# A change to a kernel

A Trainium2 kernel in Tile for eight cores. Each change is traced through the code before it is run; then its result is given, and at the end why.

## The inputs

From the reference program:

~~~python
kernel_name = 'mk_adj_resnorm_d2_adj_r2_5b0937'
~~~

The reference program's inputs, by name, type and shape, before any split over the cores:

~~~text
x: bfloat16 [16, 512, 128]
adj: bfloat16 [512, 512]
L0_gnn_W1: bfloat16 [256, 128]
L0_gnn_b1: bfloat16 [256]
L0_gnn_g1: bfloat16 [256]
L0_gnn_be1: bfloat16 [256]
L0_gnn_W2: bfloat16 [128, 256]
L0_gnn_b2: bfloat16 [128]
L0_gnn_g2: bfloat16 [128]
L0_gnn_be2: bfloat16 [128]
L1_gnn_alpha_train: bfloat16 [512]
L1_gnn_w: bfloat16 [128, 128]
L1_gnn_d: bfloat16 [128]
L1_gnn_fc_in_w: bfloat16 [128, 128]
L1_gnn_fc_in_b: bfloat16 [128]
~~~

## The kernel

This version passes the check below.

~~~python
import concourse.bass as bass
import concourse.tile as tile
from concourse import mybir
from concourse.kernels.custom_comms.operand import DstId, get_peer_info, remote_transfer
from concourse.libnrt import ArmIdentity
from math import comb
BF = mybir.dt.bfloat16
F32 = mybir.dt.float32
ALU = mybir.AluOpType
ACT = mybir.ActivationFunctionType
AX = mybir.AxisListType
EPS = 1e-5
DT = 0.125
SH = 0.125
GROUPS = [list(range(8))]
BY_LOGICAL = {ArmIdentity(k, n=128).logical: ArmIdentity(k, n=128).pa for k in range(128)}
def input_shard_spec():
    return {"x": (("core_a", "core_b", "hbm"), None, None)}
def kernel(tc, ins, outs):
    nc = tc.nc
    out = outs[0]
    V, S, P, T = nc.vector, nc.scalar, nc.gpsimd, nc.tensor
    with tc.sbuf_pool(name="c", bufs=1) as sb, tc.psum_pool(name="pm", bufs=8) as pm:
        def st(shape, dt, name):
            return sb.tile(shape, dt, name=name)
        def bank(nm, dt=F32):
            return pm.tile([128, 512 if dt == F32 else 1024], dt, name=nm, tag="bank")
        wn = st([128, 128], BF, "wn")
        vec = st([8, 128], BF, "vec")
        al = st([128, 4], BF, "al")
        A = st([128, 4, 512], BF, "A")
        X = st([128, 2, 512], BF, "X")
        w1n = st([128, 2, 128], BF, "w1n")
        w2n = st([128, 256], BF, "w2n")
        fcw = st([128, 128], BF, "fcw")
        ident = st([128, 128], BF, "ident")
        ident2 = st([128, 128], BF, "ident2")
        dI = st([128, 128], BF, "dI")
        ones = st([128, 128], BF, "ones")
        mones = st([128, 1], BF, "mones")
        Cb = st([128, 128], BF, "Cb")
        ex1 = st([128, 2, 3], F32, "ex1")
        ex2 = st([128, 3], F32, "ex2")
        ev1 = st([128, 8, 6], F32, "ev1")
        ev2 = st([128, 8, 3], F32, "ev2")
        GX2 = st([128, 8, 4, 64], BF, "GX2")
        GX3 = st([128, 8, 4, 64], BF, "GX3")
        G3 = st([128, 4, 512], BF, "G3")
        every = [st([128, 8, 512], BF, f"every{b}") for b in range(2)]
        pid = nc.tensor.partition_id()
        coefs = sorted({comb(k, j) for k in range(8) for j in range(k + 1)})
        sid = {c: st([128, 128], BF, f"sid{c}") for c in coefs + [9]}
        fcs = {c: st([128, 128], BF, f"fcs{c}") for c in sorted({comb(8, j) for j in range(9)})}
        with tc.collective(replica_groups=GROUPS, shared_outs=[ev1[:], ev2[:], GX2[:], GX3[:], every[0][:], every[1][:]], sems=10) as cc, \
                tc.manual_schedule():
            S.preload_act_table_set("natural_log_exp_and_others")
            adj = ins["adj"].rearrange("(p k) m -> p k m", k=4)
            nc.sync.dma_start(A[:, 0:2, :], adj[:, 0:2, :])
            nc.scalar.dma_start(A[:, 2:4, :], adj[:, 2:4, :])
            nc.sync.dma_start(X[:], ins["x"].rearrange("b (p k) d -> p b (k d)", k=4))
            nc.sync.dma_start(w1n[:], ins["L0_gnn_W1"].rearrange("(c p) d -> p c d", c=2))
            nc.sync.dma_start(al[:], ins["L1_gnn_alpha_train"].rearrange("(p k) -> p k", k=4))
            nc.sync.dma_start(wn[:], ins["L1_gnn_w"][:, :])
            nc.sync.dma_start(vec[4:5, :], ins["L1_gnn_d"][:].unsqueeze(0))
            nc.sync.dma_start(vec[0:2, :], ins["L0_gnn_g1"].rearrange("(c p) -> c p", c=2))
            nc.sync.dma_start(vec[2:4, :], ins["L0_gnn_be1"].rearrange("(c p) -> c p", c=2))
            nc.sync.dma_start(vec[5:6, :], ins["L1_gnn_fc_in_b"][:].unsqueeze(0))
            nc.sync.dma_start(vec[6:7, :], ins["L0_gnn_g2"][:].unsqueeze(0))
            nc.sync.dma_start(vec[7:8, :], ins["L0_gnn_be2"][:].unsqueeze(0))
            V.memset(ones[:], 1.0)
            V.memset(mones[:], -1.0)
            V.memset(ex1[:], 1.0)
            V.memset(ex2[:], 1.0)
            eps = st([128, 1], F32, "eps")
            V.memset(eps[:], EPS)
            shb = st([128, 1], F32, "shb")
            V.memset(shb[:], SH)
            P.affine_select(out=ident[:], in_=ones[:], compare_op=ALU.is_equal, fill=0.0, base=0,
                            pattern=[[-1, 128]], channel_multiplier=1)
            nc.gpsimd.dma_start(fcw[:], ins["L1_gnn_fc_in_w"][:, :])
            nc.gpsimd.dma_start(w2n[:], ins["L0_gnn_W2"][:, :])
            wide = ones[:].unsqueeze(1).to_broadcast([128, 4, 128])
            def warm(n, nm, half=False):
                wb = bank(nm)
                for _ in range(n):
                    T.matmul(wb[:], lhsT=ones[:], rhs=wide, start=True, stop=True)
                if half:
                    T.matmul(wb[:, 0:256], lhsT=ones[:], rhs=wide[:, 0:2, :], start=True, stop=True)
            warm(5, "w0", True)
            A4 = A[:].rearrange("p k (q j) -> p k j q", j=4)
            rs = st([128, 4], F32, "rs")
            junkA = st([128, 512], BF, "junkA")
            Ad = st([128, 4, 128], BF, "Ad")
            dps = bank("dps")
            ats = [bank(f"at{j}", BF) for j in range(4)]
            V.tensor_scalar(Cb[:], ident[:], 1.0 / 128, None, ALU.subtract)
            V.tensor_scalar(dI[:], ident[:], -1.0, None, ALU.mult)
            V.tensor_scalar(ident2[:], ident[:], 2.0, None, ALU.mult)
            sl = list(sid)
            for c in sl[:10]:
                V.tensor_scalar(sid[c][:], Cb[:], DT * c, None, ALU.mult)
            for k in range(4):
                P.affine_select(out=Ad[:, k, :], in_=A4[:, k, k, :], compare_op=ALU.is_equal, fill=0.0, base=0,
                                pattern=[[-1, 128]], channel_multiplier=1)
                if k % 2 == 0:
                    S.activation(junkA[:], A[:, k, :], ACT.Copy, accum_out=rs[:, k:k + 1])
                else:
                    V.tensor_reduce(rs[:, k:k + 1], A[:, k, :], AX.X, ALU.add)
            first = [True]
            def colsum(k):
                for j in range(4):
                    T.matmul(dps[:, j:j + 1], lhsT=A4[:, k, j, :], rhs=ones[:, 0:1], start=first[0], stop=False,
                             skip_group_check=True)
                    first[0] = False
            def tposeA(j, k):
                T.transpose(ats[j][:, k * 128:(k + 1) * 128], A4[:, k, j, :], ident[:])
            for k in range(2):
                colsum(k)
                for j in range(4):
                    tposeA(j, k)
            for k in range(2, 4):
                colsum(k)
            for j in range(4):
                T.matmul(dps[:, j:j + 1], lhsT=Ad[:, j, :], rhs=mones[:], start=False, stop=True, skip_group_check=True)
            for j in range(4):
                for k in range(2, 4):
                    tposeA(j, k)
            deg = st([128, 4], F32, "deg")
            dinv = st([128, 4], F32, "dinv")
            V.scalar_tensor_tensor(deg[:], dps[:, 0:4], 1.0, rs[:, 0:4], ALU.add, ALU.add)
            S.activation(deg[:], deg[:], ACT.Ln)
            S.activation(dinv[:], deg[:], ACT.Exp, scale=-0.5)
            AT = st([128, 4, 512], BF, "AT")
            for j in range(3):
                S.copy(AT[:, j, :], ats[j][:, 0:512])
            ab = st([128, 4], F32, "ab")
            S.activation(ab[:], al[:], ACT.Exp, scale=-1.0)
            Xs = st([128, 2, 4, 128], BF, "Xs")
            Xv = X[:].rearrange("p b (k d) -> p b k d", k=4)
            dR = st([128, 4, 128], BF, "dR")
            for k in range(4):
                V.tensor_scalar(Xs[:, 0, k, :], Xv[:, 0, k, :], dinv[:, k:k + 1], None, ALU.mult)
            for k in range(4):
                V.tensor_scalar(dR[:, k, :], ident[:], dinv[:, k:k + 1], None, ALU.mult)
            V.tensor_copy(AT[:, 3, :], ats[3][:, 0:512])
            V.tensor_scalar(ab[:], ab[:], 1.0, 2.0 / DT, ALU.add, ALU.mult)
            for k in range(2):
                P.tensor_scalar(Xs[:, 1, k, :], Xv[:, 1, k, :], dinv[:, k:k + 1], None, ALU.mult)
            V.tensor_scalar(Xs[:, 1, 2, :], Xv[:, 1, 2, :], dinv[:, 2:3], None, ALU.mult)
            V.reciprocal(ab[:], ab[:])
            V.tensor_scalar(Xs[:, 1, 3, :], Xv[:, 1, 3, :], dinv[:, 3:4], None, ALU.mult)
            G = st([128, 4, 512], BF, "G")
            G4 = G[:].rearrange("p k (q j) -> p k j q", j=4)
            for k in range(4):
                P.tensor_tensor(A4[:, k, k, :], A4[:, k, k, :], ident[:], ALU.subtract)
            P.tensor_scalar(G[:, 3, :], A[:, 3, :], ab[:, 3:4], None, ALU.mult)
            drow = st([128, 512], F32, "drow")
            aggT = st([128, 2, 512], BF, "aggT")
            wT = st([128, 128], BF, "wT")
            w1T = st([128, 256], BF, "w1T")
            tp = bank("tp", BF)
            T.transpose(tp[:, 256:384], w1n[:, 0, :], ident[:])
            T.transpose(tp[:, 384:512], w1n[:, 1, :], ident[:])
            T.transpose(tp[:, 0:128], wn[:], ident[:])
            agg = [bank("agg0")]
            def agg_id(b):
                for j in range(4):
                    T.matmul(agg[b][:, j * 128:(j + 1) * 128], lhsT=Xs[:, b, j, :], rhs=ident[:],
                             start=(j == 0), stop=False, skip_group_check=True)
            def agg_mm(b, j):
                T.matmul(agg[b][:], lhsT=Xs[:, b, j, :], rhs=AT[:, j, :], start=False, stop=(j == 3), skip_group_check=True)
            agg_id(0)
            for j in range(2):
                agg_mm(0, j)
            drp = bank("drp")
            T.matmul(drp[:], lhsT=ones[:], rhs=dR[:].rearrange("p k q -> p (k q)"), start=True, stop=True)
            for j in range(2, 4):
                agg_mm(0, j)
            S.copy(drow[:], drp[:])
            S.copy(w1T[:], tp[:, 256:512])
            for k in (0, 1):
                S.activation(G[:, k, :], A[:, k, :], ACT.Copy, scale=ab[:, k:k + 1])
            asum = st([128, 2], F32, "asum")
            ahl = st([128, 2], BF, "ahl")
            def scale_agg(b):
                V.tensor_tensor_reduce(aggT[:, b, :], agg[b][:], drow[:], 1.0, 0.0, ALU.mult, ALU.add, asum[:, b:b + 1])
            fm = st([128, 1], F32, "fm")
            fb = st([128, 1], F32, "fb")
            V.tensor_reduce(fm[:], fcw[:], AX.X, ALU.add)
            scale_agg(0)
            V.tensor_scalar(G[:, 2, :], A[:, 2, :], ab[:, 2:3], None, ALU.mult)
            agg.append(bank("agg1"))
            agg_id(1)
            for j in range(4):
                agg_mm(1, j)
            tv = bank("tv", BF)
            T.transpose(tv[:, 0:8], vec[:], ident[0:8, 0:8])
            T.transpose(tv[:, 512:640], w2n[:, 0:128], ident[:])
            T.transpose(tv[:, 640:768], w2n[:, 128:256], ident[:])
            h1 = {}
            bs = st([128, 2, 2, 6], F32, "bs")
            def do_w1(b):
                for c in range(2):
                    h1[c, b] = bank(f"h1{c}{b}")
                    T.matmul(h1[c, b][:], lhsT=w1T[:, c * 128:(c + 1) * 128], rhs=aggT[:, b, :], start=True, stop=True)
            do_w1(0)
            scale_agg(1)
            vc = st([128, 8], F32, "vc")
            V.tensor_copy(vc[:], tv[:, 0:8])
            ssq = st([128, 2], F32, "ssq")
            junk1 = st([128, 512], BF, "junk1")
            S.activation(junk1[:], h1[0, 0][:], ACT.Square, scale=1.0 / 32, accum_out=ssq[:, 0:1])
            V.tensor_tensor(asum[:, 0:1], asum[:, 0:1], asum[:, 1:2], ALU.add)
            V.bn_stats(bs[:, 1, 0, :], h1[1, 0][:])
            do_w1(1)
            V.tensor_copy(ahl[:, 0:1], asum[:, 0:1])
            V.tensor_tensor(ahl[:, 1:2], asum[:, 0:1], ahl[:, 0:1], ALU.subtract)
            smp = bank("smp")
            T.matmul(smp[:, 0:1], lhsT=w1T[:, 0:128], rhs=ahl[:, 0:1], start=True, stop=False)
            T.matmul(smp[:, 0:1], lhsT=w1T[:, 0:128], rhs=ahl[:, 1:2], start=False, stop=True)
            S.activation(junk1[:], h1[0, 1][:], ACT.Square, scale=1.0 / 32, accum_out=ssq[:, 1:2])
            xtp = bank("xtp", BF)
            for b in range(2):
                for k in range(4):
                    T.transpose(xtp[:, b * 512 + k * 128:b * 512 + (k + 1) * 128], Xv[:, b, k, :], ident[:])
            V.bn_stats(bs[:, 1, 1, :], h1[1, 1][:])
            m2 = st([128, 1], F32, "m2")
            V.tensor_scalar(ex1[:, 0, 1:2], smp[:, 0:1], 1.0 / 1024, None, ALU.mult)
            V.tensor_tensor(m2[:], ex1[:, 0, 1:2], ex1[:, 0, 1:2], ALU.mult)
            V.bn_aggr(ex1[:, 1, 1:3], bs[:, 1].rearrange("p b s -> p (b s)"))
            V.scalar_tensor_tensor(ex1[:, 0, 2:3], ssq[:, 0:1], ssq[:, 1:2], m2[:], ALU.add, ALU.subtract)
            inc1 = cc.remote_dma_broadcast_einops(ev1[:], ex1[:].rearrange("p c s -> p (c s)"),
                                                  remote_sem=cc.sems[0], repeat="R p f -> S p R f")
            cc.wait_inc(cc.sems[0], inc1, acquire=[ev1[:]])
            hs = st([128, 2, 2, 512], BF, "hs")
            for b in range(2):
                S.activation(hs[:, 0, b, :], h1[0, b][:], ACT.Copy, scale=vc[:, 0:1])
            V.tensor_scalar(hs[:, 1, 0, :], h1[1, 0][:], vc[:, 1:2], None, ALU.mult)
            S.activation(hs[:, 1, 1, :], h1[1, 1][:], ACT.Copy, scale=vc[:, 1:2])
            V.tensor_copy(wT[:], tp[:, 0:128])
            dc = st([128, 1], F32, "dc")
            V.tensor_scalar(dc[:], vc[:, 4:5], 0.0, 1.0, ALU.max, ALU.min)
            wTd = st([128, 128], BF, "wTd")
            V.tensor_scalar(wTd[:], wT[:], dc[:], None, ALU.mult)
            xT = st([128, 2, 512], BF, "xT")
            w2T = st([128, 256], BF, "w2T")
            S.copy(w2T[:], tv[:, 512:768])
            GT = st([128, 4, 512], BF, "GT")
            gs = st([128, 2, 4, 64], BF, "gs")
            gts = [bank(f"gt{h}", BF) for h in range(2)]
            for h in range(2):
                for jj in range(2):
                    for k in range(4):
                        o = jj * 512 + k * 128
                        T.transpose(gts[h][:, o:o + 128], G4[:, k, h * 2 + jj, :], ident[:])
            wp = bank("wp")
            T.matmul(wp[:, 0:128], lhsT=wT[:], rhs=wTd[:], start=True, stop=False)
            T.matmul(wp[:, 0:128], lhsT=ident[:], rhs=dI[:], start=False, stop=True)
            D = st([128, 128], BF, "D")
            S.copy(GT[:, 0:2, :].rearrange("p j n -> p (j n)"), gts[0][:])
            V.tensor_copy(GT[:, 2:4, :].rearrange("p j n -> p (j n)"), gts[1][:])
            warm(2, "w3")
            Pq = st([128, 10, 128], BF, "Pq")
            D2 = st([128, 128], BF, "D2")
            def Pk(k):
                return Pq[:, k if k < 4 else k + 1, :]
            P.tensor_copy(Pk(0), Cb[:])
            P.tensor_scalar(fb[:], vc[:, 5:6], 1.0 / SH, None, ALU.mult)
            P.tensor_tensor(fm[:], fb[:], fm[:], ALU.subtract)
            P.tensor_scalar(fm[:], fm[:], 1.0 / 128, None, ALU.mult)
            for c in fcs:
                P.tensor_scalar(fcs[c][:], fcw[:], fm[:], float(c), ALU.add, ALU.mult)
            for c in sl[10:]:
                P.tensor_scalar(sid[c][:], Cb[:], DT * c, None, ALU.mult)
            def gpow(i):
                gp = bank(f"gp{i}")
                for j in range(4):
                    for k in range(4):
                        rhs = GT[:, k, bass.ds(pid * 64, 64)] if i == 0 else gs[:, 0, k, :]
                        T.matmul(gp[:, j * 64:(j + 1) * 64], lhsT=G4[:, k, j, :], rhs=rhs, start=(k == 0), stop=(k == 3))
                return gp
            S.activation(D[:], wp[:, 0:128], ACT.Copy, scale=DT)
            gp0 = gpow(0)
            p1 = wp
            T.matmul(p1[:, 128:256], lhsT=ident[:], rhs=Cb[:], start=True, stop=False, skip_group_check=True)
            T.matmul(p1[:, 128:256], lhsT=D[:], rhs=Cb[:], start=False, stop=True, skip_group_check=True)
            T.matmul(p1[:, 256:384], lhsT=ident2[:], rhs=D[:], start=False, stop=False, skip_group_check=True)
            T.matmul(p1[:, 256:384], lhsT=D[:], rhs=D[:], start=False, stop=True, skip_group_check=True)
            mv1 = st([128, 2, 2], F32, "mv1")
            sd1 = st([128, 2], F32, "sd1")
            rs1 = st([128, 2], F32, "rs1")
            mg1 = st([128, 2], F32, "mg1")
            u1 = st([128, 2], F32, "u1")
            for c in range(2):
                V.bn_aggr(mv1[:, c, :], ev1[:, :, 3 * c:3 * c + 3])
            S.activation(rs1[:], mv1[:, :, 1], ACT.Ln, bias=eps[:])
            V.tensor_tensor(mg1[:], mv1[:, :, 0], vc[:, 0:2], ALU.mult)
            S.activation(sd1[:], rs1[:], ACT.Exp, scale=0.5)
            S.activation(rs1[:], rs1[:], ACT.Exp, scale=-0.5)
            for c in range(2):
                V.scalar_tensor_tensor(u1[:, c:c + 1], sd1[:, c:c + 1], vc[:, 2 + c:3 + c], mg1[:, c:c + 1], ALU.mult, ALU.subtract)
            hT = st([128, 2, 2, 512], BF, "hT")
            w2s = st([128, 256], BF, "w2s")
            o2 = {}
            bs2 = st([128, 2, 6], F32, "bs2")
            def relu(c, b):
                V.tensor_scalar(hT[:, c, b, :], hs[:, c, b, :], u1[:, c:c + 1], 0.0, ALU.add, ALU.max)
            def do_w2(b):
                o2[b] = bank(f"o2{b}")
                for c in (0, 1):
                    T.matmul(o2[b][:], lhsT=w2s[:, c * 128:(c + 1) * 128], rhs=hT[:, c, b, :], start=(c == 0), stop=(c == 1))
            for c in range(2):
                S.activation(w2s[:, c * 128:(c + 1) * 128], w2T[:, c * 128:(c + 1) * 128], ACT.Copy, scale=rs1[:, c:c + 1])
            relu(0, 0)
            relu(1, 0)
            relu(1, 1)
            relu(0, 1)
            do_w2(0)
            do_w2(1)
            S.copy(Pk(1), p1[:, 128:256])
            S.copy(D2[:], p1[:, 256:384])
            S.copy(gs[:, 0, :, :].rearrange("p j c -> p (j c)"), gp0[:, 0:256])
            S.activation(xT[:].rearrange("p b n -> p (b n)"), xtp[:], ACT.Identity, bias=vc[:, 7:8])
            p2 = bank("p2")
            T.matmul(p2[:, 0:256], lhsT=ident[:], rhs=Pq[:, 0:2, :], start=True, stop=False, skip_group_check=True)
            T.matmul(p2[:, 0:256], lhsT=D2[:], rhs=Pq[:, 0:2, :], start=False, stop=True, skip_group_check=True)
            T.matmul(p2[:, 256:384], lhsT=ident2[:], rhs=D2[:], start=False, stop=False, skip_group_check=True)
            T.matmul(p2[:, 256:384], lhsT=D2[:], rhs=D2[:], start=False, stop=True, skip_group_check=True)
            S.copy(Pq[:, 2:5, :].rearrange("p k e -> p (k e)"), p2[:, 0:384])
            gp1 = gpow(1)
            S.copy(gs[:, 1, :, :].rearrange("p j c -> p (j c)"), gp1[:, 0:256])
            p3 = bank("p3")
            p3o = p3[:].rearrange("p (k e) -> p k e", k=4)
            T.matmul(p3o, lhsT=ident[:], rhs=Pq[:, 0:4, :], start=True, stop=False)
            T.matmul(p3o, lhsT=Pq[:, 4, :], rhs=Pq[:, 0:4, :], start=False, stop=True)
            S.copy(Pq[:, 5:9, :].rearrange("p k e -> p (k e)"), p3[:])
            V.bn_stats(bs2[:, 0, :], o2[0][:])
            V.bn_stats(bs2[:, 1, :], o2[1][:])
            V.bn_aggr(ex2[:, 1:3], bs2[:].rearrange("p b s -> p (b s)"))
            inc2 = cc.remote_dma_broadcast_einops(ev2[:], ex2[:], remote_sem=cc.sems[1], repeat="R p f -> S p R f")
            cc.wait_inc(cc.sems[1], inc2, acquire=[ev2[:]])
            incg2 = cc.remote_dma_broadcast_einops(GX2[:].rearrange("p r j c -> p r (j c)"), gs[:, 0].rearrange("p j c -> p (j c)"),
                                                   remote_sem=cc.sems[2], repeat="R p f -> S p R f")
            cc.wait_inc(cc.sems[2], incg2, acquire=[GX2[:]])
            incg3 = cc.remote_dma_broadcast_einops(GX3[:].rearrange("p r j c -> p r (j c)"), gs[:, 1].rearrange("p j c -> p (j c)"),
                                                   remote_sem=cc.sems[3], repeat="R p f -> S p R f")
            cc.wait_inc(cc.sems[3], incg3, acquire=[GX3[:]])
            os2 = st([128, 2, 512], BF, "os2")
            for b in range(2):
                V.tensor_scalar(os2[:, b, :], o2[b][:], vc[:, 6:7], None, ALU.mult)
            z = {}
            for b in range(2):
                for h in range(2):
                    z[b, h] = bank(f"z{b}{h}")
            for b in range(2):
                for k in range(4):
                    T.matmul(z[b, k // 2][:, (k % 2) * 128:(k % 2 + 1) * 128], lhsT=xT[:, b, k * 128:(k + 1) * 128], rhs=Cb[:],
                             start=(k % 2 == 0), stop=False, skip_group_check=True)
            M = st([128, 9, 128], BF, "M")
            def do_M(i, jjs=range(3), mp=None):
                mp = mp or bank(f"mp{i}")
                for jj in jjs:
                    j = 3 * i + jj
                    o = mp[:, jj * 128:(jj + 1) * 128]
                    T.matmul(o, lhsT=fcs[comb(8, j)][:], rhs=Pk(8 - j), start=(jj == jjs[0] and len(jjs) > 1), stop=(j == 8), skip_group_check=True)
                    for q in range(0, 8 - j):
                        cq = comb(q + j, j)
                        if j == 0 and q == 0:
                            cq = 9
                        T.matmul(o, lhsT=sid[cq][:], rhs=Pk(q), start=False, stop=(q == 7 - j), skip_group_check=True)
                return mp
            def evac_M(i, mp):
                V.tensor_copy(M[:, 3 * i:3 * i + 3, :].rearrange("p j e -> p (j e)"), mp[:, 0:384])
            mp2 = do_M(2)
            p4 = bank("p4")
            T.matmul(p4[:, 0:128], lhsT=ident[:], rhs=Pk(4), start=True, stop=False)
            T.matmul(p4[:, 0:128], lhsT=Pq[:, 4, :], rhs=Pk(4), start=False, stop=True)
            mp1 = do_M(1)
            mv2 = st([128, 2], F32, "mv2")
            s2 = st([128, 1], F32, "s2")
            mg2 = st([128, 1], F32, "mg2")
            V.bn_aggr(mv2[:], ev2[:])
            V.tensor_tensor(mg2[:], mv2[:, 0:1], vc[:, 6:7], ALU.mult)
            S.activation(s2[:], mv2[:, 1:2], ACT.Ln, bias=eps[:])
            S.activation(s2[:], s2[:], ACT.Exp, scale=-0.5)
            S.copy(Pk(8), p4[:, 0:128])
            oT = st([128, 2, 512], BF, "oT")
            for b in range(2):
                V.tensor_scalar(oT[:, b, :], os2[:, b, :], mg2[:], s2[:], ALU.subtract, ALU.mult)
            S.copy(M[:, 6:9, :].rearrange("p j e -> p (j e)"), mp2[:, 0:384])
            def do_z(b):
                for k in range(4):
                    T.matmul(z[b, k // 2][:, (k % 2) * 128:(k % 2 + 1) * 128], lhsT=oT[:, b, k * 128:(k + 1) * 128], rhs=Cb[:],
                             start=False, stop=True, skip_group_check=True)
            def ln_stats(zd, za, ss, b6, ja):
                nd, na = len(zd), len(za)
                for g in range(max(nd, na)):
                    if g < nd:
                        V.bn_stats(b6[:, g, :], zd[g])
                    if g < na:
                        S.activation(ja[:], za[g], ACT.Square, scale=128 ** -0.5, accum_out=ss[:, nd + g, 1:2])
                for g in range(nd):
                    V.bn_aggr(ss[:, g, :], b6[:, g, :])
            def layernorm(zd, za, dst, shift, nm):
                nd, na = len(zd), len(za)
                ss = st([128, nd + na, 2], F32, f"ss{nm}")
                b6 = st([128, nd, 6], F32, f"b6{nm}")
                ja = st([128, 128], BF, f"ja{nm}")
                ln_stats(zd, za, ss, b6, ja)
                S.activation(ss[:, :, 1], ss[:, :, 1], ACT.Ln, bias=eps[:])
                S.activation(ss[:, :, 1], ss[:, :, 1], ACT.Exp, scale=-0.5)
                for g in range(max(nd, na)):
                    if g < nd:
                        V.tensor_scalar(dst(g), zd[g], ss[:, g, 1:2], shift, ALU.mult, ALU.add)
                    if g < na:
                        S.activation(dst(nd + g), za[g], ACT.Copy, bias=shift, scale=ss[:, nd + g, 1:2])
            def blk(t, i):
                return t[:, i * 128:(i + 1) * 128]
            y = st([128, 2, 4, 128], BF, "y")
            do_z(0)
            do_z(1)
            mp0 = do_M(0, (2, 1))
            for b in range(2):
                layernorm([blk(z[b, 0], 0), blk(z[b, 0], 1)], [blk(z[b, 1], 0), blk(z[b, 1], 1)],
                          lambda g: y[:, b, g, :], SH, f"a{b}")
            for j in range(4):
                P.tensor_copy(G3[:, j, :].rearrange("p (r c) -> p r c", r=8), GX3[:, :, j, :])
            U = st([128, 3, 2, 512], BF, "U")
            def do_u(i, b):
                up = bank(f"u{i}{b}")
                for j in range(4):
                    rhs = GT[:, j, :] if i == 1 else GX2[:, :, j, :]
                    T.matmul(up[:], lhsT=y[:, b, j, :], rhs=rhs, start=(j == 0), stop=(j == 3))
                if i == 1:
                    V.tensor_copy(U[:, i, b, :], up[:])
                else:
                    S.copy(U[:, i, b, :], up[:])
            def do_yT(b):
                yp = bank(f"yp{b}", BF)
                for k in range(4):
                    T.transpose(yp[:, k * 128:(k + 1) * 128], y[:, b, k, :], ident[:])
                V.tensor_copy(U[:, 0, b, :], yp[:, 0:512])
            Zp = {}
            Zs = {}
            def reg(stage, b, k):
                if (stage, b) == (0, 1):
                    return blk(Zp[stage, b, k], 0)
                return blk(Zp[stage, b, k // 2], k % 2)
            def do_m(stage, b, ks=range(4), ii=range(3)):
                own = (stage, b) == (0, 1)
                for k in ks:
                    if ii[0] == 0 and (own or k % 2 == 0):
                        Zp[stage, b, k if own else k // 2] = bank(f"Z{stage}{b}{k}")
                for i in ii:
                    for k in ks:
                        T.matmul(reg(stage, b, k), lhsT=U[:, i, b, k * 128:(k + 1) * 128], rhs=M[:, 3 * stage + i, :],
                                 start=((own or k % 2 == 0) and i == 0), stop=(stage == 2 and i == 2), skip_group_check=True)
            def do_app(stage, b, ks=range(4)):
                for k in ks:
                    for j in range(4):
                        T.matmul(reg(stage, b, k), lhsT=G3[:, j, k * 128:(k + 1) * 128], rhs=Zs[stage + 1, b][:, j, :], start=False, stop=(j == 3),
                                 skip_group_check=True)
            def evac(stage, b):
                zs = Zs[stage, b] = st([128, 4, 128], BF, f"Zs{stage}{b}")
                V.tensor_copy(zs[:, 0:2, :].rearrange("p k e -> p (k e)"), Zp[stage, b, 0][:, 0:256])
                S.copy(zs[:, 2:4, :].rearrange("p k e -> p (k e)"), Zp[stage, b, 1][:, 0:256])
            o_sb = [st([128, 4, 128], BF, f"o_sb{b}") for b in range(2)]
            ov = out.rearrange("(r b) (p k) d -> p r b (k d)", b=2, k=4)
            def gather(b, pieces):
                flat = o_sb[b][:].rearrange("p k d -> p (k d)")
                parts = [(1, 4), (4, 8)]
                for arm in tc.SwitchCoreId([mybir.EngineType.Pool, mybir.EngineType.SP], n=128):
                    r = arm.logical % 8
                    pa0 = BY_LOGICAL[arm.logical - r]
                    for lo, hi, *sems in pieces:
                        for (q0, q1), sem in zip(parts, sems):
                            if q0 <= r < q1:
                                cc.remote_dma_fused([remote_transfer(
                                    dst_ids=[DstId(rid=pa0.rid, pnc=pa0.pnc)], dma_engine_mask=get_peer_info(arm.pa, pa0).peer_dma_mask,
                                    remote_sem=cc.sems[sem].sem, src=flat[:, lo:hi], dst=every[b][:, r, lo:hi])])
                    if r == 0:
                        for lo, hi, *sems in pieces:
                            for (q0, q1), sem in zip(parts, sems):
                                total = sum(bin(get_peer_info(BY_LOGICAL[arm.logical + q], pa0).peer_dma_mask).count("1") for q in range(q0, q1))
                                cc.wait_inc(cc.sems[sem], total, acquire=[every[b][:, q0:q1, lo:hi]], expected_ns=1500)
                                nc.sync.dma_start(ov[:, q0:q1, b, lo:hi], every[b][:, q0:q1, lo:hi])
            do_u(1, 0)
            do_yT(0)
            do_M(0, (0,), mp0)
            do_u(2, 0)
            evac_M(1, mp1)
            do_u(1, 1)
            do_m(2, 0)
            evac(2, 0)
            do_yT(1)
            evac_M(0, mp0)
            do_m(1, 0)
            do_app(1, 0)
            evac(1, 0)
            do_m(0, 0)
            do_app(0, 0)
            ss0 = st([128, 4, 2], F32, "ss0")
            b60 = st([128, 2, 6], F32, "b60")
            ja0 = st([128, 128], BF, "ja0")
            ln_stats([reg(0, 0, 0), reg(0, 0, 1)], [reg(0, 0, 2), reg(0, 0, 3)], ss0, b60, ja0)
            S.activation(ss0[:, :, 1], ss0[:, :, 1], ACT.Ln, bias=eps[:])
            S.activation(ss0[:, :, 1], ss0[:, :, 1], ACT.Exp, scale=-0.5)
            do_u(2, 1)
            for k in range(2):
                V.tensor_scalar(o_sb[0][:, k, :], reg(0, 0, k), ss0[:, k, 1:2], None, ALU.mult)
                S.activation(o_sb[0][:, k + 2, :], reg(0, 0, k + 2), ACT.Copy, scale=ss0[:, k + 2, 1:2])
            nc.sync.dma_start(ov[:, 0, 0, :], o_sb[0][:].rearrange("p k d -> p (k d)"))
            gather(0, [(0, 512, 4, 5)])
            do_m(2, 1, ii=(0, 1))
            do_m(1, 1, ii=(0, 1))
            do_m(2, 1, ii=(2,))
            evac(2, 1)
            do_m(1, 1, ii=(2,))
            do_m(0, 1, ii=(0,))
            do_app(1, 1)
            evac(1, 1)
            do_m(0, 1, ii=(1, 2))
            do_app(0, 1)
            ssf = st([128, 4, 2], F32, "ssf")
            b6f = st([128, 4, 6], F32, "b6f")
            def f_std(h):
                sv = ssf[:, 2 * h:2 * h + 2, 1]
                S.activation(sv, sv, ACT.Ln, bias=eps[:])
                S.activation(sv, sv, ACT.Exp, scale=-0.5)
            def f_norm(k):
                if k % 2 == 0:
                    V.tensor_scalar(o_sb[1][:, k, :], reg(0, 1, k), ssf[:, k, 1:2], None, ALU.mult)
                else:
                    S.activation(o_sb[1][:, k, :], reg(0, 1, k), ACT.Copy, scale=ssf[:, k, 1:2])
            V.bn_stats(b6f[:, 0, :], reg(0, 1, 0))
            S.activation(ja0[:], reg(0, 1, 1), ACT.Square, scale=128 ** -0.5, accum_out=ssf[:, 1, 1:2])
            V.bn_aggr(ssf[:, 0, :], b6f[:, 0, :])
            f_std(0)
            for k in (2, 3):
                V.bn_stats(b6f[:, k, :], reg(0, 1, k))
            f_norm(0)
            f_norm(1)
            for k in (2, 3):
                V.bn_aggr(ssf[:, k, :], b6f[:, k, :])
            f_std(1)
            f_norm(2)
            f_norm(3)
            nc.sync.dma_start(ov[:, 0, 1, :], o_sb[1][:].rearrange("p k d -> p (k d)"))
            gather(1, [(0, 256, 6, 7), (256, 512, 8, 9)])
~~~

## The check

Each version is built for the chip and then run in the instruction-level simulator with its race detector on. The run must end, and the outputs must be finite and agree with the reference within bounds. A version can fail by a data race, a semaphore race, a deadlock, NaN or inf, wrong values, a read of memory that it has not written, or a refusal by the build. The simulator fills memory that was never written with NaN and refuses most reads of bytes that still belong to an earlier tile. Tile gives a tile its slot at its first write; tiles of one tag take their slots in the order in which the code first writes them, while other ready work may be reordered; a deadlock over slots is found when the kernel is built.

## Change 1, to the kernel above

~~~diff
--- before.py
+++ after.py
@@ -131,29 +131,31 @@
             S.activation(deg[:], deg[:], ACT.Ln)
             S.activation(dinv[:], deg[:], ACT.Exp, scale=-0.5)
             AT = st([128, 4, 512], BF, "AT")
-            for j in range(3):
-                S.copy(AT[:, j, :], ats[j][:, 0:512])
             ab = st([128, 4], F32, "ab")
-            S.activation(ab[:], al[:], ACT.Exp, scale=-1.0)
             Xs = st([128, 2, 4, 128], BF, "Xs")
             Xv = X[:].rearrange("p b (k d) -> p b k d", k=4)
             dR = st([128, 4, 128], BF, "dR")
-            for k in range(4):
-                V.tensor_scalar(Xs[:, 0, k, :], Xv[:, 0, k, :], dinv[:, k:k + 1], None, ALU.mult)
-            for k in range(4):
+            def xs(E, b, k):
+                E.tensor_scalar(Xs[:, b, k, :], Xv[:, b, k, :], dinv[:, k:k + 1], None, ALU.mult)
+            V.tensor_copy(AT[:, 0, :], ats[0][:, 0:512])
+            for k in range(2):
+                S.activation(dR[:, k, :], ident[:], ACT.Copy, scale=dinv[:, k:k + 1])
+            for k in range(2, 4):
                 V.tensor_scalar(dR[:, k, :], ident[:], dinv[:, k:k + 1], None, ALU.mult)
-            V.tensor_copy(AT[:, 3, :], ats[3][:, 0:512])
-            V.tensor_scalar(ab[:], ab[:], 1.0, 2.0 / DT, ALU.add, ALU.mult)
             for k in range(2):
-                P.tensor_scalar(Xs[:, 1, k, :], Xv[:, 1, k, :], dinv[:, k:k + 1], None, ALU.mult)
-            V.tensor_scalar(Xs[:, 1, 2, :], Xv[:, 1, 2, :], dinv[:, 2:3], None, ALU.mult)
-            V.reciprocal(ab[:], ab[:])
-            V.tensor_scalar(Xs[:, 1, 3, :], Xv[:, 1, 3, :], dinv[:, 3:4], None, ALU.mult)
+                xs(V, 0, k)
+            for k in range(2, 4):
+                xs(P, 0, k)
+            S.copy(AT[:, 1, :], ats[1][:, 0:512])
+            for j in range(2, 4):
+                V.tensor_copy(AT[:, j, :], ats[j][:, 0:512])
+            xs(P, 1, 0)
+            for k in range(1, 4):
+                xs(V, 1, k)
             G = st([128, 4, 512], BF, "G")
             G4 = G[:].rearrange("p k (q j) -> p k j q", j=4)
-            for k in range(4):
+            for k in (0, 2, 1, 3):
                 P.tensor_tensor(A4[:, k, k, :], A4[:, k, k, :], ident[:], ALU.subtract)
-            P.tensor_scalar(G[:, 3, :], A[:, 3, :], ab[:, 3:4], None, ALU.mult)
             drow = st([128, 512], F32, "drow")
             aggT = st([128, 2, 512], BF, "aggT")
             wT = st([128, 128], BF, "wT")
@@ -169,17 +171,18 @@
                              start=(j == 0), stop=False, skip_group_check=True)
             def agg_mm(b, j):
                 T.matmul(agg[b][:], lhsT=Xs[:, b, j, :], rhs=AT[:, j, :], start=False, stop=(j == 3), skip_group_check=True)
-            agg_id(0)
-            for j in range(2):
-                agg_mm(0, j)
             drp = bank("drp")
             T.matmul(drp[:], lhsT=ones[:], rhs=dR[:].rearrange("p k q -> p (k q)"), start=True, stop=True)
-            for j in range(2, 4):
+            agg_id(0)
+            for j in range(4):
                 agg_mm(0, j)
             S.copy(drow[:], drp[:])
+            S.activation(ab[:], al[:], ACT.Exp, scale=-1.0)
             S.copy(w1T[:], tp[:, 256:512])
-            for k in (0, 1):
-                S.activation(G[:, k, :], A[:, k, :], ACT.Copy, scale=ab[:, k:k + 1])
+            V.tensor_scalar(ab[:], ab[:], 1.0, 2.0 / DT, ALU.add, ALU.mult)
+            V.reciprocal(ab[:], ab[:])
+            S.activation(G[:, 0, :], A[:, 0, :], ACT.Copy, scale=ab[:, 0:1])
+            P.tensor_scalar(G[:, 1, :], A[:, 1, :], ab[:, 1:2], None, ALU.mult)
             asum = st([128, 2], F32, "asum")
             ahl = st([128, 2], BF, "ahl")
             def scale_agg(b):
@@ -193,10 +196,6 @@
             agg_id(1)
             for j in range(4):
                 agg_mm(1, j)
-            tv = bank("tv", BF)
-            T.transpose(tv[:, 0:8], vec[:], ident[0:8, 0:8])
-            T.transpose(tv[:, 512:640], w2n[:, 0:128], ident[:])
-            T.transpose(tv[:, 640:768], w2n[:, 128:256], ident[:])
             h1 = {}
             bs = st([128, 2, 2, 6], F32, "bs")
             def do_w1(b):
@@ -206,32 +205,37 @@
             do_w1(0)
             scale_agg(1)
             vc = st([128, 8], F32, "vc")
-            V.tensor_copy(vc[:], tv[:, 0:8])
             ssq = st([128, 2], F32, "ssq")
             junk1 = st([128, 512], BF, "junk1")
+            m2 = st([128, 1], F32, "m2")
             S.activation(junk1[:], h1[0, 0][:], ACT.Square, scale=1.0 / 32, accum_out=ssq[:, 0:1])
-            V.tensor_tensor(asum[:, 0:1], asum[:, 0:1], asum[:, 1:2], ALU.add)
+            do_w1(1)
             V.bn_stats(bs[:, 1, 0, :], h1[1, 0][:])
-            do_w1(1)
-            V.tensor_copy(ahl[:, 0:1], asum[:, 0:1])
-            V.tensor_tensor(ahl[:, 1:2], asum[:, 0:1], ahl[:, 0:1], ALU.subtract)
+            S.activation(asum[:, 0:1], asum[:, 0:1], ACT.Identity, bias=asum[:, 1:2])
+            S.copy(ahl[:, 0:1], asum[:, 0:1])
+            S.activation(ahl[:, 1:2], ahl[:, 0:1], ACT.Identity, bias=asum[:, 0:1], scale=-1.0)
             smp = bank("smp")
             T.matmul(smp[:, 0:1], lhsT=w1T[:, 0:128], rhs=ahl[:, 0:1], start=True, stop=False)
             T.matmul(smp[:, 0:1], lhsT=w1T[:, 0:128], rhs=ahl[:, 1:2], start=False, stop=True)
             S.activation(junk1[:], h1[0, 1][:], ACT.Square, scale=1.0 / 32, accum_out=ssq[:, 1:2])
+            S.activation(ex1[:, 0, 1:2], smp[:, 0:1], ACT.Copy, scale=1.0 / 1024)
+            S.activation(m2[:], smp[:, 0:1], ACT.Square, scale=1.0 / 1024)
+            tv = bank("tv", BF)
+            T.transpose(tv[:, 0:8], vec[:], ident[0:8, 0:8])
+            T.transpose(tv[:, 512:640], w2n[:, 0:128], ident[:])
+            T.transpose(tv[:, 640:768], w2n[:, 128:256], ident[:])
+            S.copy(vc[:], tv[:, 0:8])
             xtp = bank("xtp", BF)
             for b in range(2):
                 for k in range(4):
                     T.transpose(xtp[:, b * 512 + k * 128:b * 512 + (k + 1) * 128], Xv[:, b, k, :], ident[:])
             V.bn_stats(bs[:, 1, 1, :], h1[1, 1][:])
-            m2 = st([128, 1], F32, "m2")
-            V.tensor_scalar(ex1[:, 0, 1:2], smp[:, 0:1], 1.0 / 1024, None, ALU.mult)
-            V.tensor_tensor(m2[:], ex1[:, 0, 1:2], ex1[:, 0, 1:2], ALU.mult)
             V.bn_aggr(ex1[:, 1, 1:3], bs[:, 1].rearrange("p b s -> p (b s)"))
             V.scalar_tensor_tensor(ex1[:, 0, 2:3], ssq[:, 0:1], ssq[:, 1:2], m2[:], ALU.add, ALU.subtract)
             inc1 = cc.remote_dma_broadcast_einops(ev1[:], ex1[:].rearrange("p c s -> p (c s)"),
                                                   remote_sem=cc.sems[0], repeat="R p f -> S p R f")
             cc.wait_inc(cc.sems[0], inc1, acquire=[ev1[:]])
+            V.tensor_scalar(G[:, 3, :], A[:, 3, :], ab[:, 3:4], None, ALU.mult)
             hs = st([128, 2, 2, 512], BF, "hs")
             for b in range(2):
                 S.activation(hs[:, 0, b, :], h1[0, b][:], ACT.Copy, scale=vc[:, 0:1])
@@ -375,7 +379,7 @@
             p4 = bank("p4")
             T.matmul(p4[:, 0:128], lhsT=ident[:], rhs=Pk(4), start=True, stop=False)
             T.matmul(p4[:, 0:128], lhsT=Pq[:, 4, :], rhs=Pk(4), start=False, stop=True)
-            mp1 = do_M(1)
+            mp1 = do_M(1, (1, 0))
             mv2 = st([128, 2], F32, "mv2")
             s2 = st([128, 1], F32, "s2")
             mg2 = st([128, 1], F32, "mg2")
@@ -419,6 +423,7 @@
             y = st([128, 2, 4, 128], BF, "y")
             do_z(0)
             do_z(1)
+            do_M(1, (2,), mp1)
             mp0 = do_M(0, (2, 1))
             for b in range(2):
                 layernorm([blk(z[b, 0], 0), blk(z[b, 0], 1)], [blk(z[b, 1], 0), blk(z[b, 1], 1)],
~~~

### Trace

1. Hunks in order.
   - Hunk 1: AT copies move between S and V. `dR` is split S/V, `Xs` is split V/P through a new helper `xs`, the `ab` chain leaves this place, the diagonal subtraction of A runs in order 0, 2, 1, 3, and `G[:, 3, :]` leaves P.
   - Hunk 2: the `drp` matmul goes ahead of `agg_id(0)`. The `ab` chain sits after `S.copy(drow...)`. G row 0 stays on S and row 1 goes to P.
   - Hunk 3: the `tv` transposes leave this place.
   - Hunk 4: `asum`, `ahl`, `ex1[:, 0, 1:2]`, `m2` and `vc` move to S. `tv` is first written after `smp`. `G[:, 3, :]` is written by V after the first `wait_inc`.
   - Hunks 5 and 6: `mp1` is filled in two calls, blocks 1 and 0, then block 2 after `do_z`.

2. Does every part of `AT`, `Xs`, `dR` still have a writer before its first read? AT: row 0 V, row 1 S, rows 2 and 3 V. `dR`: k = 0, 1 on S with `scale=dinv[:, k:k + 1]`, k = 2, 3 on V. `Xs`: b = 0 has k = 0, 1 on V and 2, 3 on P; b = 1 has k = 0 on P, and `for k in range(1, 4): xs(V, 1, k)` gives the rest. All eight blocks are covered once, ahead of `agg_id`. The helper's operands are SBUF bf16 with an fp32 per-partition scalar, so P touches no PSUM. S and V reading `ats` in PSUM is legal.

3. Is G complete, and from finished `ab` and A? `ab` is written by `S.activation(ab[:], al[:], ACT.Exp, scale=-1.0)`, then V computes (ab + 1) * 16 and the reciprocal; only then come G row 0 (S), row 1 (P), row 2 (V, after `scale_agg(0)`) and row 3 (V). No line between the old and new places reads `ab`. The four diagonal subtractions are still written ahead of every G row, in a different order but over disjoint k, and the readers on S and V cross engines from P through tracked accesses to A. G is first read by the `gts` transposes, well after row 3.

4. Does the `agg`/`drp` exchange disturb accumulation or slots? First writes run w0, dps, at0, at1, at2, at3, tp, drp: eight slots. agg0 is ninth and needs one back; w0 has only T writes, all earlier, and dps is read last by V for `deg`, earlier in code. Inside agg0, j = 0 has start=True and clears the bank; j = 1..3 write fresh columns with clear bits and so overwrite; `agg_mm` j = 0..3 adds over all 512 columns. `drp` has its own bank. The drp matmul waits on `dR`, which depends on `dinv` and `ident` alone, so T stalling there feeds nothing back.

5. Slots through the moved `tv`. Order after agg0: agg1, h100, h110, h101, h111, smp, tv, xtp, gt0. tp stays until `V.tensor_copy(wT[:], tp[:, 0:128])`.
   - At h111: tp, agg1 and four h1 make 6, and agg1 is freed by `scale_agg(1)`, written before `do_w1(1)`.
   - At smp: tp, four h1, smp = 6.
   - At tv: 7. At xtp: 8 even if smp still holds its slot, and its last reader (`m2`) precedes `tv`.
   - At gt0: the h1 tiles have been read by `hs`, tp by `wT` and tv by `w2T`, all written earlier.
   
   Could the `hs` reads wait on T behind gt0? They need `vc`, which needs the first `tv` transpose, ahead of gt0 on T. No cycle forms.

6. Is anything reading `vc` before its new write? `S.copy(vc[:], tv[:, 0:8])` comes before the first send. The first readers are `hs` on S and V, then `dc`, `fb`, `mg1`, `u1`, `xT`: all below. The transpose of `vec` [8, 128] gives [128, 8], an even count of bf16. The same bank also takes columns 512 to 767 from T while S wants to read columns 0 to 7. All three transposes precede the copy in code, and same-bank pairs of two engines within one tile are serialised by Tile, so the copy meets a settled bank.

7. The sum arithmetic on S. `asum[:, 0:1]` = 1 * asum0 + asum1, with the bias read from column 1 and the output over column 0; elementwise in place, one value per partition. `ahl[:, 0:1]` is its bf16 rounding. `ahl[:, 1:2]` = -1 * ahl0 + asum0, the residual with the right sign; both terms were subtracted as asum - ahl before. ScalarE computes func(scale * in + bias) in fp32 with a [128, 1] bias, as the Trainium skill's page "ScalarE: Activation LUTs" states. Same-engine read-after-write still needs a wait, and these are ordinary tracked tile accesses. Identity was in use for `xT` under the same table set.

8. Mean and variance. `smp` has start=True then start=False on one column, then two S reads: `ex1[:, 0, 1:2]` = smp/1024, and `m2` = Square(smp/1024), the mean squared. The variance line then takes ssq0 + ssq1 - m2; ssq has scale (1/32)² = 1/1024, consistent. `m2` is now allocated before its S write. The ssq[:, 1:2] square stands before these on S. `ex1` columns: memset of ones, S column 1, V columns 2 and the second half; the send follows all of them in code. Semaphore 0, `inc1` and the wait are unchanged.

9. Does `V.tensor_scalar(G[:, 3, :]...)` after the wait stall a send? It sits on V after the last `ex1` write, and needs only A and `ab`; no waiter for `ev1` is ahead of it except at the acquire itself, which concerns `ev1`. Peers therefore still receive the sends.

10. `mp1` in two calls. First call, jjs = (1, 0): jj = 1 has start = (1 == 1 and 2 > 1) = True, clearing the bank; j = 4 uses `fcs[70]`, Pk(4) and q = 0..3, in columns 128:256. The bits there are set by that first write and q adds. jj = 0: start False, columns 0:128 clear, overwritten by `fcs[56]` with Pk(5), then q = 0..4 add.
    Second call, jjs = (2,): `len(jjs) > 1` is False, so start is False; `mp or bank(...)` keeps the given tile. j = 5: `fcs[56]` with Pk(3) in 256:384. Do those columns carry stale bits? The True start at jj = 1 cleared the whole 2 KiB bank on all four quadrants, and only columns 0:256 were written since, so the first write overwrites and q = 0..2 add. `do_z` and mp0 write other banks, as mp1 stays live until `evac_M(1, mp1)`. The Trainium skill's page "PSUM — Partial Sum Buffer" gives this clearing rule and the overwrite-where-clear rule.

11. Slots there: z00..z11, mp2, p4, mp1 make 7, mp0 the eighth; first-write order is unchanged because mp1's first write stays in place. The late block waits behind `do_z`, which needs `oT` from `os2`, `mg2` and `s2`; none needs mp1. `evac_M(1, mp1)` follows `do_u(2, 0)`, after the block, so columns 256:384 are written before the read.

12. Weighing. Every moved write precedes its readers, PSUM groups keep one bank-clearing start each, and slot releases precede demands in code. The riskiest new access is the late write of mp1 columns 256:384 without a start; it is closed by `start=(jj == jjs[0] and len(jjs) > 1)` in the first call, which cleared the bank. The second is the `vc` copy on S, closed by its position before `hs`. The forecast is a pass.

Verdict before the run: it passes the check (chance of passing: 90 in 100).

### Result

The version passed the check.

## Why change 1 passed

A near version read memory that it had not written, or went out of bounds:

~~~text
concourse.bass_interp.WorkerFailure: Worker process crashed during simulation: 1 (exit code 1), 2 (exit code 1), 3 (exit code 1), 4 (exit code 1), 5 (exit code 1), 6 (exit code 1), 7 (exit code 1), 8 (exit code 1)
Worker 1 raised RuntimeError: Attempt to read data for sbuf tensor ab_250 (id: 55) accessed memory that's uninitialized
(The other workers' errors are in this exception's `raised`, and on stderr.)
~~~

From that version to this one:

~~~diff
--- before.py
+++ after.py
@@ -157,5 +157,4 @@
             for k in (0, 2, 1, 3):
                 P.tensor_tensor(A4[:, k, k, :], A4[:, k, k, :], ident[:], ALU.subtract)
-            P.tensor_scalar(G[:, 1, :], A[:, 1, :], ab[:, 1:2], None, ALU.mult)
             drow = st([128, 512], F32, "drow")
             aggT = st([128, 2, 512], BF, "aggT")
@@ -184,4 +183,5 @@
             V.reciprocal(ab[:], ab[:])
             S.activation(G[:, 0, :], A[:, 0, :], ACT.Copy, scale=ab[:, 0:1])
+            P.tensor_scalar(G[:, 1, :], A[:, 1, :], ab[:, 1:2], None, ALU.mult)
             asum = st([128, 2], F32, "asum")
             ahl = st([128, 2], BF, "ahl")
~~~

The easiest place to break was the `ab` chain. Hunk 1 removes the chain and its three steps from beside `dinv`, and hunk 2 puts them back below `S.copy(drow[:], drp[:])`. Every reader of `ab` must then be written below `V.reciprocal(ab[:], ab[:])`. In this version all four are: G row 0 on S, then `P.tensor_scalar(G[:, 1, :], A[:, 1, :], ab[:, 1:2], None, ALU.mult)`, then row 2 after `scale_agg(0)` and row 3 after the first `cc.wait_inc`.

The near version had that P line right after the A diagonal subtractions, above the first write of `ab`. Tile takes dependencies from accesses in the order of the code, so that read had no earlier write to wait for, and the later writes could only come after it. The message names `ab_250` as uninitialized, and the two versions differ only in where this line stands, so the pairing is fixed by the diff; the rule that an unwritten read is refused is the checker's. In the passing kernel the chain stood above the G lines, which protected them. The near version on a chip was not run.

`mp1` also holds: its first call has a start that clears the whole bank, so the later block without a start overwrites columns 256:384, by the PSUM page's rule.

The trace in hindsight. The forecast was right. Step 3 decided it: it lists the writers of `ab` ahead of G rows 0, 1, 2 and 3, which is the order the near version broke. Step 10 closed the other new order, `mp1` in two calls. Step 12 ranks the late `mp1` write as the riskiest access; the near run shows that the moved `ab` readers were at least as easy to get wrong. The result settles, for the build, the slot sequence of steps 4, 5 and 11, and, for the simulator, the sums moved to S in steps 7 and 8 and the late `vc` copy of step 6. No step rested on a left-out line.

To carry over. When a change moves a small computed operand later in the code, list every reader of it on every engine and check that each one is written below the write whose value it needs. When a PSUM group is split in two calls, find the one start that clears the bank before the later columns are written.
